# A change to a kernel

A Trainium2 kernel in raw Bass for eight cores. Each change is traced through the code before it is run; then its result is given, and at the end why.

## The inputs

From the reference program:

~~~python
kernel_name = 'mk_adaln_attn_ffn_d1_seqx_r8_4dcc5e'
~~~

The reference program's inputs, by name, type and shape, before any split over the cores:

~~~text
x: float32 [2, 512, 128]
cond_1024: float32 [2, 128]
L0_cond_Wx: float32 [128, 512]
L0_cond_Wh: float32 [128, 512]
L0_cond_b: float32 [512]
L0_attn_W_qkv: float32 [128, 384]
L0_attn_b_qkv: float32 [384]
L0_attn_ln_w: float32 [128]
L0_attn_ln_b: float32 [128]
L0_cond2_W_z: float32 [128, 128]
L0_cond2_U_z: float32 [128, 128]
L0_cond2_C_z: float32 [128, 128]
L0_cond2_b_z: float32 [128]
L0_cond2_W_r: float32 [128, 128]
L0_cond2_U_r: float32 [128, 128]
L0_cond2_C_r: float32 [128, 128]
L0_cond2_b_r: float32 [128]
L0_cond2_W: float32 [128, 128]
L0_cond2_U: float32 [128, 128]
L0_cond2_C: float32 [128, 128]
L0_cond2_b: float32 [128]
L0_ffn_gate: float32 [128, 8]
L0_ffn_W1: float32 [8, 128, 256]
L0_ffn_b1: float32 [8, 256]
L0_ffn_W2: float32 [8, 256, 128]
L0_ffn_b2: float32 [8, 128]
~~~

## The kernel

This version passes the check below. Parts that the changes do not touch are left out, as marked.

~~~python
from contextlib import ExitStack
import numpy as np
import concourse.bass as bass
from concourse import mybir
F32 = mybir.dt.float32
BF16 = mybir.dt.bfloat16
F16 = mybir.dt.float16
I32 = mybir.dt.int32
ALU = mybir.AluOpType
ACT = mybir.ActivationFunctionType
AX = mybir.AxisListType
CORES = 8
B, T, D = 2, 512, 128
QUARTERS = CORES // B
CH = T // QUARTERS
NCH = T // CH
# ... lines 17 to 20 left out
LN_EPS = 1e-5
NE, HID = 8, 256
KH = HID // 128
PARTS = 3
LSTM_ROUGH, LSTM_SWEEPS = 6, 13
GRU_ROUGH, GRU_SWEEPS = 8, 16
# ... lines 27 to 34 left out
def recurrent_kernel(nc: bass.Bass, t_in, out: bass.AP):
    with ExitStack() as ctx:
        def sb(name, shape, dt=F32):
            return ctx.enter_context(nc.sbuf_tensor(name, shape, dt))
        def sem(name):
            return ctx.enter_context(nc.semaphore(name))
# ... lines 41 to 45 left out
        BROWS = 96
        wx_x = sb("wx_x", [128, 4 * D + T])
        wx, xT = wx_x[:, 0:4 * D], wx_x[:, 4 * D:4 * D + T]
# ... lines 49 to 53 left out
        lnw, lnb = small[:, LNW:LNW + 1], small[:, LNB:LNB + 1]
        gate_w = small[:, GATE:GATE + NE]
        unit_rows = small[:, BIAS:BIAS + D]
        own_at = sb("own_at", [1, 1], I32)
# ... lines 58 to 62 left out
        qkv, gu, gc, gx = (rest[:, n * 3 * D:(n + 1) * 3 * D] for n in range(4))
        wv = sb("wv", [128, D])
        gu_neg = sb("gu_neg", [128, 3 * D], BF16)
        u_neg = sb("u_neg", [128, D])
# ... lines 67 to 72 left out
        bias_parts = sb("bias_parts", [BROWS, D], BF16)
        bias_all = sb("bias_all", [BROWS, D])
        NBIAS, GRU_BIAS, QKV_BIAS = 10, 4, 7
        gate_rows = sb("gate_rows", [BROWS, NBIAS])
        pick_gate = sb("pick_gate", [BROWS, NBIAS, CH], BF16)
# ... lines 78 to 82 left out
        neg_half = sb("neg_half", [128, NCH])
        mask = sb("mask", [128, WIDE])
        v_mean = sb("v_mean", [128, 2])
        x_lnb = sb("x_lnb", [128, T])
# ... lines 87 to 100 left out
        g_rz16 = sb("g_rz16", [128, NCH, 3, CH], F16)
        g_keep16 = g_rz16[:, :, 2, :]
        g_cand16 = sb("g_cand16", [128, NCH, CH], F16)
        g_new16 = sb("g_new16", [128, NCH, CH], F16)
        l_d = [sb(f"l_d{p}", [128, T + 1], BF16) for p in range(2)]
# ... lines 106 to 112 left out
        g_d = [sb(f"g_d{p}", [128, T + 1 + p * CH], BF16) for p in range(2)]
        own_change = g_d[1][:, T + 1:T + 1 + CH]
        g_all_d = sb("g_all_d", [128, NCH, CH], F16)
        g_rz = sb("g_rz", [128, NCH, 2, CH])
        g_keep = sb("g_keep", [128, NCH, CH])
        g_rh = [sb(f"g_rh{p}", [128, NCH, CH]) for p in range(2)]
        g_cand = sb("g_cand", [128, NCH, CH])
# ... lines 120 to 123 left out
        square_sum = sb("square_sum", [128, NCH])
        var_eps = sb("var_eps", [128, NCH])
        rstd = sb("rstd", [128, NCH])
        normed = sb("normed", [128, NCH, D])
        x2T = sb("x2T", [128, T])
# ... lines 129 to 135 left out
        shares = sb("shares", [128, NE])
        top = sb("top", [128, 8])
        struck = sb("struck", [128, NE])
        gates = sb("gates", [128, NE])
        gates_T = sb("gates_T", [NE, 128])
# ... lines 141 to 147 stand in the diff
        ps = ctx.enter_context(nc.psum_tensor("ps", [128, 8, 512], F32))
        G_BANK = NCH
        def l_pre(j, g, n=1):
            return ps[:, j, g * CH:(g + n) * CH]
        def g_pre(j, g):
            return ps[:, j, 0:CH] if g == 0 else ps[:, G_BANK + j, 2 * (g - 1) * CH:(2 * g - 1) * CH]
# ... lines 154 to 161 left out
        def attn(j, lo, n=CH, rows=128):
            return ps[0:rows, j, lo:lo + n]
        cond_rows_pre = ps[0:BROWS, G_BANK + NCH - 1, 0:D]
        GAP_BANK, GAP_UNITS = 5, 4
        UNIT_AT = [(GAP_BANK, u) for u in range(GAP_UNITS)] + [(bank, at) for bank in range(4) for at in (1, 2, 3)]
        UNIT_GROUPS = [(0, 4), (4, 7), (7, 10), (10, 13), (13, 16)]
        def units_pre(lo, hi):
            bank, at = UNIT_AT[lo]
            return ps[:, bank, at * CH:(at + hi - lo) * CH]
        ROWS_AT = [(6, 0), (7, 0), (0, 0), (1, 0), (5, 0), (2, 0), (3, 0), (6, 1)]
        GROUPS_FOR_ROWS = [1, 1, 2, 3, 3, 4, 5, 5]
        def expert_rows(e):
            bank, at = ROWS_AT[e]
            return ps[:, bank, at * D:(at + 1) * D]
        logits, fixed_rows, most_row = ps[:, 4, 3 * D:3 * D + NE], ps[:, 4, 2 * D:3 * D], ps[0:1, 7, D:2 * D]
        gates_T_pre = ps[0:NE, GAP_BANK, D:2 * D]
        wx16_ready, x16_ready, x16_neg_ready = sem("wx16_ready"), sem("x16_ready"), sem("x16_neg_ready")
        first_in, x_in, wh_in, small_in = sem("first_in"), sem("x_in"), sem("wh_in"), sem("small_in")
# ... lines 180 to 185 stand in the diff
        stage_sems = []
        def stage_sem(name):
            stage_sems.append(sem(name))
            return stage_sems[-1]
        qkv_pre, qkv_ready = stage_sem("qkv_pre"), stage_sem("qkv_ready")
        s_pre, s_ready, o_pre = stage_sem("s_pre"), stage_sem("s_ready"), stage_sem("o_pre")
        sq_ready, var_ready, rstd_ready = stage_sem("sq_ready"), stage_sem("var_ready"), stage_sem("rstd_ready")
        norm_step_dve, norm_step, normT_pre, x2_ready = stage_sem("norm_step_dve"), stage_sem("norm_step"), stage_sem("normT_pre"), stage_sem("x2_ready")
# ... lines 194 to 200 left out
        fixed_rows_pre, own_consts, w1_cast = stage_sem("fixed_rows_pre"), sem("own_consts"), sem("w1_cast")
        stored = stage_sem("stored")
        GATE_STEPS = 6
        moved_ready, most_pre, settled_step = stage_sem("moved_ready"), stage_sem("most_pre"), stage_sem("settled_step")
        sweep_sems = []
        def sweep_sem(name):
            sweep_sems.append(sem(name))
# ... lines 208 to 210 left out
        l_h_ready, l_d_ready, l_guess_ready = sweep_sem("l_h_ready"), sweep_sem("l_d_ready"), sweep_sem("l_guess_ready")
        g_r_pre, g_z_pre, g_keep_ready = sweep_sem("g_r_pre"), sweep_sem("g_z_pre"), sweep_sem("g_keep_ready")
        g_r_ready, g_z_ready = sweep_sem("g_r_ready"), sweep_sem("g_z_ready")
        g_rh_ready, g_cand_pre, g_cand_ready = sweep_sem("g_rh_ready"), sweep_sem("g_cand_pre"), sweep_sem("g_cand_ready")
        g_new_ready, g_h_ready, g_d_ready = sweep_sem("g_new_ready"), sweep_sem("g_h_ready"), sweep_sem("g_d_ready")
        g_guess_ready = sweep_sem("g_guess_ready")
        l_all_d_ready, g_all_d_ready = sweep_sem("l_all_d_ready"), sweep_sem("g_all_d_ready")
        arrived, go = sem("arrived"), [sem("go0"), sem("go1")]
        block = ctx.enter_context(nc.Block())
        def wait(eng, s, count):
            if count > 0:
                eng.wait_ge(s, count)
        def both_at_once(k, rough):
            return TWO_GATES_FROM <= k < rough
        def kept(eng, s, k0, rough):
            k = k0 + s // NCH
            if both_at_once(k, rough):
                eng.wait_ge(g_z_ready, s + 1)
            else:
                eng.wait_ge(g_keep_ready, s + 1 - ((rough - TWO_GATES_FROM) * NCH if rough and k >= rough else 0))
        def nth(s, k0, first):
            return s + 1 - max(0, first - k0) * NCH
# ... lines 233 to 254 left out
        def general_path(eng, stages, skip=None, before=None):
# ... lines 256 to 262 left out
                if skip:
                    branch.branch_hint(skip)
            with nc.body(redo, valid_engines=[eng.engine]):
                stages()
                eng.br(done)
# ... lines 268 to 274 stand in the diff
            def load(dst, src, s):
                sp.dma_start(dst, src).then_inc(s, 16)
            load(wx_x[:, 0:FIRST_COLS], t_in["wx_x"][:, 0:FIRST_COLS], first_in)
            load(wx_x[:, FIRST_COLS:], t_in["wx_x"][:, FIRST_COLS:], x_in)
            sp.wait_ge(first_in, 16)
            load(wh[:, :], t_in["Wh"], wh_in)
            sp.wait_ge(wh_in, 16)
            load(rest[:, :], t_in["rest"], rest_in)
            sp.wait_ge(rest_in, 16)
            w1_in = t_in["W1"].rearrange("e d (k h) -> d e k h", k=KH)
            w2_in = t_in["W2"].rearrange("e (k p) d -> p e k d", p=128)
            for n in range(FFN_PIECES):
                part = slice(n * NE // FFN_PIECES, (n + 1) * NE // FFN_PIECES)
# ... lines 288 to 309 left out
        def _(pool):
# ... lines 311 to 315 left out
            for x in l_d + g_d + g_rough + [l_h, g_h]:
# ... lines 317 to 321 left out
            pool.memset(neg_half[:, :], -0.5)
# ... lines 323 to 333 left out
                pool.wait_ge(pool_step, n[0])
            pool.wait_ge(small_in, 16)
            for g in range(3):
                at = cond_rows[:, g, GRU_BIAS + g:BROWS:BROWS // PARTS]
                link(pool.tensor_scalar(at, at, cond, None, ALU.add))
# ... lines 339 to 349 stand in the diff
                full_sweeps(pool, lambda k, n: None, L_PEELED, lambda side: barrier(pool, side))
                barrier(pool, 0)
                inv_deviation()
                barrier(pool, 1)
                full_sweeps(pool, lambda k, n: None, G_PEELED, lambda side: barrier(pool, side))
            general_path(pool, stages)
        @block.scalar
        def _(act):
            act.dma_start(small[:, :], t_in["small"]).then_inc(small_in, 16)
            def lstm(k0, n, rough=0, beside={}):
                for s in range(n + LAG):
                    k, j = k0 + s // NCH, s % NCH
                    if s in beside:
                        beside[s]()
                    ifo, cell = (l_ifo16, l_g16) if k < rough else (l_ifo, l_g)
                    if s < n:
                        act.wait_ge(l_pre_ready, s + 1)
                        act.activation(cell[:, j, :], l_pre(j, 3), ACT.Tanh).then_inc(l_g_ready, 1)
                    if s >= LAG:
                        before, i = k0 + (s - LAG) // NCH, (s - LAG) % NCH
                        tc = l_tc16 if before < rough else l_tc
                        act.wait_ge(l_c_ready, s - LAG + 1)
                        act.activation(tc[:, i, :], l_c[:, i * CH:(i + 1) * CH], ACT.Tanh).then_inc(l_tc_ready, 1)
                    if s < n:
                        act.activation(ifo[:, j, :, :].rearrange("p g t -> p (g t)"), l_pre(j, 0, 3),
                                       ACT.Sigmoid).then_inc(l_ifo_ready, 1)
# ... lines 376 to 378 left out
                               ACT.Copy).then_inc(qkv_ready, 1)
            def attention(first=0, beside=None):
                def square(j):
                    act.wait_ge(o_pre, j + 1)
                    wait(act, sq_ready, j)
# ... lines 384 to 412 stand in the diff
                        act.activation(rz[:, j, 0, :], g_pre(j, 0), ACT.Sigmoid).then_inc(g_r_ready, 1)
                        act.wait_ge(g_z_pre, s + 1)
                        if both_at_once(k, rough):
                            act.activation(g_rz16[:, j, 1:3, :].rearrange("p g t -> p (g t)"), g_both_updates(j),
                                           ACT.Sigmoid).then_inc(g_z_ready, 1)
                        else:
                            act.activation(rz[:, j, 1, :], g_pre(j, 1), ACT.Sigmoid).then_inc(g_z_ready, 1)
                            act.activation(keep[:, j, :], g_pre(j, 1), ACT.Sigmoid, scale=-1.0).then_inc(g_keep_ready, 1)
                    if s in beside:
                        beside[s]()
            def experts(at, steps=0):
                def units(group):
                    lo, hi = UNIT_GROUPS[group]
                    act.wait_ge(hid_pre, group + 1)
                    act.activation(hidden[:, lo:hi, :].rearrange("p u t -> p (u t)"), units_pre(lo, hi),
                                   ACT.Relu).then_inc(hid_ready, 1)
                wait(act, g_h_ready, steps)
                act.activation(h_own[:, :], g_h[:, bass.ds(at + 1, CH)], ACT.Copy).then_inc(h_own_ready, 1)
# ... lines 431 to 433 left out
                act.activation(shares[:, :], shifted[:, :], ACT.Sigmoid, bias=first_lead[:, 0:1],
                               scale=2.0).then_inc(shares_ready, 1)
# ... lines 436 to 440 left out
            def own_x2(at):
                act.wait_ge(x2_ready, NCH)
                act.activation(x2_own[:, :], x2T[:, bass.ds(at, CH)], ACT.Copy).then_inc(x2_own_ready, 1)
            def guarded_base():
                act.wait_ge(base_ready, 1)
                act.activation(base_guard[:, :], h_base[:, :], ACT.Copy, scale=GUARD).then_inc(base_guard_ready, 1)
            def w1_rounded(i):
                def step():
                    if i == 0:
                        act.wait_ge(ffn_in, 16 * (FFN_LOADS + 1))
                    act.activation(w1_guard[:, i, :], w1[:, i, :], ACT.Copy, scale=1.0 / GUARD).then_inc(w1_cast, 1)
# ... lines 452 to 458 left out
            def input_negative():
                act.wait_ge(rest_in, 16)
                act.activation(gx_neg[:, :], gx[:, D:2 * D], ACT.Copy, scale=-1.0).then_inc(neg_ready, 1)
            def pick_negative():
                act.wait_ge(gates_picked, 1)
                act.activation(pick_neg[:, :], pick_gate[:, GRU_BIAS + 1, :], ACT.Copy, scale=-1.0).then_inc(neg_ready, 1)
# ... lines 465 to 467 left out
            def own_offset():
# ... lines 469 to 471 left out
            at, = offset
# ... lines 473 to 476 left out
            def stages():
# ... lines 478 to 483 left out
                full_sweeps(act, gru, G_PEELED, lambda side: barrier(act, side))
# ... lines 485 to 487 left out
        def _(dve):
# ... lines 489 to 503 left out
            dve.tensor_copy(x16[:, 0:CH], xT[:, 0:CH]).then_inc(x16_ready, 1)
            dve.tensor_copy(wx16[:, 2 * D:4 * D], wx[:, 2 * D:4 * D]).then_inc(wx16_ready, 1)
            dve.wait_ge(x_in, 16)
            dve.tensor_copy(x16[:, CH:T], xT[:, CH:T]).then_inc(x16_ready, 1)
            dve.wait_ge(x16_ready, 2)
            dve.tensor_scalar(x16_neg[:, :], x16[:, :], -1.0, None, ALU.mult).then_inc(x16_neg_ready, 1)
            dve.wait_ge(small_in, 16)
            dve.tensor_copy(cond16[:, :], cond).then_inc(prep_step, 1)
            dve.tensor_copy(bias_parts[:, :], bias).then_inc(prep_step, 1)
            dve.wait_ge(prep_step, 2)
            dve.tensor_tensor(bias_rest[:, :], bias, bias_parts[:, :], ALU.subtract).then_inc(prep_step, 1)
            def lstm(k0, n, rough=0, beside={}):
                for s in range(n + LAG):
# ... lines 517 to 519 left out
                    if s >= LAG:
                        dve.wait_ge(l_tc_ready, s - LAG + 1)
                        if before < rough:
                            state = l_rough[before % 3][:, i * CH + 2:(i + 1) * CH + 2]
                            dve.tensor_tensor(state, l_ifo16[:, i, 2, :], l_tc16[:, i, :], ALU.mult).then_inc(l_h_ready, 1)
                        else:
                            state = l_h[:, i * CH + 1:(i + 1) * CH + 1]
                            dve.tensor_tensor(state, l_ifo[:, i, 2, :], l_tc[:, i, :], ALU.mult).then_inc(l_h_ready, 1)
                    if s < n:
                        dve.wait_ge(l_ifo_ready, s + 1)
                        dve.wait_ge(l_g_ready, s + 1)
                        dve.tensor_tensor(ig[:, j, :], ifo[:, j, 0, :], cell[:, j, :], ALU.mult).then_inc(l_ig_ready, 1)
                    if s >= LAG and before >= rough:
                        change = l_d[before % 2][:, i * CH + 1:(i + 1) * CH + 1]
                        dve.wait_ge(l_h_ready, s - LAG + 1)
                        if before:
                            dve.wait_ge(l_guess_ready, nth(s - LAG, k0, max(1, rough)))
                            dve.tensor_tensor(change, state, l_guess(i), ALU.subtract).then_inc(l_d_ready, 1)
                        else:
                            dve.tensor_copy(change, state).then_inc(l_d_ready, 1)
# ... lines 540 to 545 left out
                    if s < n:
                        dve.wait_ge(l_ig_ready, s + 1)
                        if j:
                            wait(dve, l_c_ready, s)
                        dve.tensor_tensor_scan(l_c[:, j * CH:(j + 1) * CH], ifo[:, j, 1, :], ig[:, j, :],
                                               l_c[:, j * CH - 1:j * CH] if j else 0.0, ALU.mult,
                                               ALU.add).then_inc(l_c_ready, 1)
            def prep(ins):
                ins.then_inc(prep_step, 1)
            def bias_second():
                dve.wait_ge(prep_step, BIAS_REST)
                prep(dve.tensor_copy(bias_parts[0:64, :], bias_rest[0:64, :]))
            def bias_third():
                dve.wait_ge(prep_step, BIAS_REST + 1)
# ... lines 560 to 563 left out
            def wh_negative():
                dve.wait_ge(prep_step, WH_PART0)
                prep(dve.tensor_scalar(wh_neg[:, :], wh_parts[:, 0, :], -1.0, None, ALU.mult))
            HALVES = [slice(0, 2 * D), slice(2 * D, 4 * D)]
            def wh_left(half):
                def step():
                    at = HALVES[half]
                    prep(dve.tensor_tensor(wh_rest[:, at], wh[:, at], wh_parts[:, 0, at], ALU.subtract))
                return step
            def wh_second():
                dve.wait_ge(prep_step, WH_REST)
                prep(dve.tensor_copy(wh_parts[:, 1, :], wh_rest[:, :]))
            def wh_third(half):
                def step():
                    at = HALVES[half]
                    dve.wait_ge(prep_step, WH_PART1)
                    prep(dve.tensor_tensor(wh_parts[:, 2, at], wh_rest[:, at], wh_parts[:, 1, at], ALU.subtract))
                return step
            def value_sum():
                dve.wait_ge(rest_in, 16)
# ... lines 584 to 586 left out
            def means():
                dve.wait_ge(prep_step, BIAS_SUM)
# ... lines 589 to 591 left out
            def centred():
                dve.wait_ge(prep_step, BIAS_MEAN)
                prep(dve.tensor_scalar(wv[:, :], qkv[:, 2 * D:3 * D], v_mean[:, 0:1], None, ALU.subtract))
            def all_biases():
                dve.wait_ge(cond_rows_sum, 1)
                prep(dve.scalar_tensor_tensor(out=bias_all[:, :], in0=bias, scalar=v_mean[0:BROWS, 1:2], in1=cond_rows_pre,
                                              op0=ALU.subtract, op1=ALU.add))
            def bias_step(n):
                def step():
                    dve.wait_ge(prep_step, BIAS_ALL + n)
                    if n == 0:
                        prep(dve.tensor_copy(bias_parts[:, :], bias_all[:, :]))
                    elif n == 1:
                        prep(dve.tensor_tensor(bias_rest[:, :], bias_all[:, :], bias_parts[:, :], ALU.subtract))
                    elif n == 2:
                        prep(dve.tensor_copy(bias_parts[0:64, :], bias_rest[0:64, :]))
                    else:
                        prep(dve.tensor_tensor(bias_parts[0:32, :], bias_rest[0:32, :], bias_parts[0:32, :], ALU.subtract))
                return step
            def gu_first():
                prep(dve.tensor_copy(gu_parts[:, 0, :], gu))
            def gu_negative():
                dve.wait_ge(prep_step, GU_PART0)
                prep(dve.tensor_scalar(gu_neg[:, :], gu_parts[:, 0, :], -1.0, None, ALU.mult))
            def gu_left():
                prep(dve.tensor_tensor(gu_rest[:, :], gu[:, 0:2 * D], gu_parts[:, 0, 0:2 * D], ALU.subtract))
            def gu_second():
                dve.wait_ge(prep_step, GU_REST)
                prep(dve.tensor_copy(gu_parts[:, 1, 0:2 * D], gu_rest[:, :]))
# ... lines 621 to 667 stand in the diff
                add_x(3)
            def own_state(at):
                dve.tensor_copy(h_base[:, :], g_h[:, bass.ds(at + 1, CH)]).then_inc(base_ready, 1)
            def gru(k0, n, rough=0, own_at=None, beside={}):
                def reset_state(s):
                    k, j = k0 + s // NCH, s % NCH
                    rz, states = (g_rz16 if k < rough else g_rz), (g_rough[(k - 1) % 3] if k <= rough else g_h)
                    rh = (g_rh16 if k < rough else g_rh)[k % 2]
                    dve.wait_ge(g_r_ready, s + 1)
                    dve.tensor_tensor(rh[:, j, :], rz[:, j, 0, :], states[:, j * CH:(j + 1) * CH],
                                      ALU.mult).then_inc(g_rh_ready, 1)
                def candidate_share(s):
                    k, j = k0 + s // NCH, s % NCH
                    rz, cand, new = (g_rz16, g_cand16, g_new16) if k < rough else (g_rz, g_cand, g_new)
                    dve.wait_ge(g_z_ready, s + 1)
                    dve.wait_ge(g_cand_ready, s + 1)
                    dve.tensor_tensor(new[:, j, :], rz[:, j, 1, :], cand[:, j, :], ALU.mult).then_inc(g_new_ready, 1)
                def new_state(s):
                    k, j = k0 + s // NCH, s % NCH
                    keep, new, h = (g_keep16, g_new16, g_rough[k % 3]) if k < rough else (g_keep, g_new, g_h)
                    kept(dve, s, k0, rough)
                    dve.wait_ge(g_new_ready, s + 1)
                    if j:
                        wait(dve, g_h_ready, s)
                    if rough and s == (BASE_SWEEP + 1) * NCH:
                        dve.wait_ge(base_ready, 1)
                    dve.tensor_tensor_scan(h[:, j * CH + 1:(j + 1) * CH + 1], keep[:, j, :], new[:, j, :],
                                           h[:, j * CH:j * CH + 1] if j else 0.0, ALU.mult, ALU.add).then_inc(g_h_ready, 1)
                def state_change(s):
                    k, j = k0 + s // NCH, s % NCH
                    at = slice(j * CH + 1, (j + 1) * CH + 1)
                    dve.wait_ge(g_h_ready, s + 1)
                    if k:
                        dve.wait_ge(g_guess_ready, nth(s, k0, max(1, rough)))
                        dve.tensor_tensor(g_d[k % 2][:, at], g_h[:, at], g_guess(j), ALU.subtract).then_inc(g_d_ready, 1)
                    else:
                        dve.tensor_copy(g_d[k % 2][:, at], g_h[:, at]).then_inc(g_d_ready, 1)
# ... lines 705 to 722 left out
                if rough:
                    dve.wait_ge(base_guard_ready, 1)
                    dve.wait_ge(g_h_ready, n)
                    dve.scalar_tensor_tensor(out=own_change, in0=g_h[:, bass.ds(own_at + 1, CH)], scalar=GUARD,
                                             in1=base_guard[:, :], op0=ALU.mult, op1=ALU.subtract).then_inc(own_change_ready, 1)
            def token_gates():
# ... lines 729 to 738 left out
                dve.scalar_tensor_tensor(out=gates[:, :], in0=struck[:, :], scalar=BELOW_LOGITS, in1=shares[:, :],
                                         op0=ALU.is_lt, op1=ALU.mult).then_inc(gate_step, 1)
                dve.wait_ge(gate_step, GATE_STEPS)
            def begin(e, total):
                dve.wait_ge(out_pre, e + 1)
                dve.tensor_scalar(total, expert_rows(e), gates[:, e:e + 1], None, ALU.mult).then_inc(sums_ready, 1)
            def add(e, total):
                dve.wait_ge(out_pre, e + 1)
                dve.scalar_tensor_tensor(out=total, in0=expert_rows(e), scalar=gates[:, e:e + 1], in1=total,
                                         op0=ALU.mult, op1=ALU.add).then_inc(sums_ready, 1)
            def weighted_sum(beside=((), (), ())):
                begin(0, sums[:, :])
                begin(1, sums_odd[:, :])
                for step in beside[0]:
                    step()
                dve.wait_ge(sums_ready, 1)
                add(2, sums[:, :])
                dve.wait_ge(sums_ready, 2)
                add(3, sums_odd[:, :])
                dve.wait_ge(fixed_rows_pre, 1)
                dve.wait_ge(sums_ready, 4)
                dve.tensor_tensor(sums_odd[:, :], fixed_rows, sums_odd[:, :], ALU.add).then_inc(sums_ready, 1)
                dve.wait_ge(sums_ready, 3)
                add(4, sums[:, :])
                for step in beside[1]:
                    step()
                dve.wait_ge(sums_ready, 5)
                add(5, sums_odd[:, :])
                for step in beside[2]:
                    step()
                dve.wait_ge(sums_ready, 6)
                add(6, sums[:, :])
                dve.wait_ge(sums_ready, 8)
                dve.tensor_tensor(sums[:, :], sums[:, :], sums_odd[:, :], ALU.add).then_inc(sums_ready, 1)
                dve.wait_ge(sums_ready, 9)
                add(NE - 1, sums[:, :])
# ... lines 775 to 786 stand in the diff
                    at = slice(j * CH + 1, (j + 1) * CH + 1)
                    dve.wait_ge(g_h_ready, GRU_SWEEPS * NCH)
                    dve.wait_ge(g_guess_ready, (GRU_SWEEPS - GRU_ROUGH) * NCH)
                    dve.tensor_tensor(g_d[(GRU_SWEEPS - 1) % 2][:, at], g_h[:, at], g_guess(j),
                                      ALU.subtract).then_inc(g_d_ready, 1)
# ... lines 792 to 800 stand in the diff
            def all_settled():
                dve.wait_ge(settled_step, 2)
                dve.tensor_scalar(settled[:, :], worst[:, :], SETTLED, None, ALU.is_le).then_inc(settled_step, 1)
            offset = []
            def own_offset():
# ... lines 806 to 815 stand in the diff
            weighted_sum([[early_gru_changes, most_moved], [worst_moved], [all_settled]])
            def stages():
                barrier(dve, 1)
                full_sweeps(dve, lstm, L_PEELED, lambda side: barrier(dve, side))
                barrier(dve, 0)
                attention()
                barrier(dve, 1)
                full_sweeps(dve, gru, G_PEELED, lambda side: barrier(dve, side))
                own_state(at)
# ... lines 825 to 828 left out
        def _(pe):
            def mm(out_, lhsT, rhs, start=False):
                return pe.matmul(out_, lhsT, rhs, start=start, stop=True, skip_group_check=True)
# ... lines 832 to 845 left out
            def exact_x(s):
                g, j = divmod(s, NCH)
                at, tokens = slice(g * D, (g + 1) * D), slice(j * CH, (j + 1) * CH)
# ... lines 849 to 855 left out
            def lstm(k0, n, rough=0):
                for s in range(n):
                    k, j = k0 + s // NCH, s % NCH
                    lo = j * CH
# ... lines 860 to 881 left out
                    elif k <= rough:
                        if s == NCH:
                            pe.wait_ge(l_g_ready, 1)
                            pe.wait_ge(l_ifo_ready, 1)
                            pe.wait_ge(prep_step, LSTM_BIAS)
                            gate_biases(0)
                            pe.wait_ge(prep_step, WH_PART0)
# ... lines 889 to 894 left out
                        if s in COND_AT:
                            gate = COND_AT.index(s)
                            if gate == 0:
                                pe.wait_ge(consts_ready, 1)
                                pe.wait_ge(cond_rows_ready, 1)
                                pe.wait_ge(rest_in, 16)
# ... lines 901 to 903 left out
                        for g in range(4):
                            if FIRST_EXACT_AT[g] == s:
                                pe.wait_ge(prep_step, WH_NEG)
# ... lines 907 to 910 left out
                        if s == rough * NCH:
                            pe.wait_ge(prep_step, WH_PART2)
# ... lines 913 to 922 left out
                        if k == rough:
                            if j == NCH - 1:
                                pe.wait_ge(prep_step, BIAS_ALL)
                            mm(l_guess(j), ident16[:, :], new[:, lo + 2:lo + 2 + CH], start=True).then_inc(l_guess_ready, 1)
                    else:
                        wait(pe, l_d_ready, nth(s - NCH, k0, rough))
                        d = l_d[(k - 1) % 2]
                        for g in range(4):
                            for part in range(1 if rough else PARTS):
                                ins = mm(l_pre(j, g), wh_parts[:, part, g * D:(g + 1) * D], d[:, lo:lo + CH])
                        if rough and k == LSTM_SWEEPS - 1:
# ... lines 934 to 938 left out
                        ins = mm(l_guess(j), ident16[:, :], d[:, lo + 1:lo + 1 + CH], start=(k == 1))
# ... lines 940 to 942 left out
            def keep_busy(count):
                for _ in range(count):
                    mm(ps[:, 0, :], warm_rhs[:, 0:128], warm_rhs[:, :], start=True)
            def gru_constants(j):
# ... lines 947 to 954 stand in the diff
                    states = l_h[:, 1 + j * CH:1 + (j + 1) * CH]
                    wait(pe, l_ifo_ready, last - (NCH - 1 - j))
                    wait(pe, l_g_ready, last - (NCH - 1 - j))
                    mm(attn(j, 0), bias_parts[:, :], pick_gate[:, QKV_BIAS, :], start=True)
                    mm(attn(j, CH), bias_parts[:, :], pick_gate[:, QKV_BIAS + 1, :])
                    mm(attn(j, 2 * CH), pick_gate[:, QKV_BIAS + 2, :], bias_parts[:, :])
                    wait(pe, l_h_ready, last - (NCH - 1 - j))
                    mm(attn(j, 0), qkv[:, 0:D], states)
                    mm(attn(j, CH), qkv[:, D:2 * D], states)
                    mm(attn(j, 2 * CH), states, wv[:, :]).then_inc(qkv_pre, 1)
                def scores(j):
                    pe.wait_ge(qkv_ready, j + 1)
                    ins = mm(attn(j, 0), qkv_chunks[:, j, 1, :], qkv_chunks[:, j, 0, :], start=True)
                    if j:
                        ins = mm(attn(j, CH, SPAN), qkv_chunks[:, j - 1, 1, :], qkv_chunks[:, j, 0, 0:SPAN])
                    ins.then_inc(s_pre, 1)
                def rows(j):
                    pe.wait_ge(s_ready, j + 1)
                    ins = mm(attn(j, 0, D), sT[:, j, 0:CH], qkv_chunks[:, j, 2, :], start=True)
                    if j:
# ... lines 975 to 998 stand in the diff
            def units_base(u):
                return mm(units_pre(u, u + 1), w1[:, u, :], h_base[:, :])
            IN_LOOP = range(GAP_UNITS, NE * KH)
            def units_early(s):
                u = s - (GRU_ROUGH * NCH + 1) + IN_LOOP[0]
                if u in IN_LOOP:
                    pe.wait_ge(g_r_ready, s + 1)
                    units_bias(u)
                u = s - ((BASE_SWEEP + 2) * NCH + 1) + IN_LOOP[0]
                if u in IN_LOOP:
                    if u == IN_LOOP[0]:
                        pe.wait_ge(base_ready, 1)
                        pe.wait_ge(ffn_in, 16 * (FFN_LOADS + 1))
                    pe.wait_ge(g_r_ready, s + 1)
                    units_base(u)
            def gru(k0, n, rough=0, early=NCH):
# ... lines 1015 to 1033 stand in the diff
                            if g == 1 and k == rough:
                                mm(g_guess(j), ident16[:, :], new[:, lo + 1:lo + 1 + CH]).then_inc(g_guess_ready, 1)
                            ins = rough_change(k, rough, g_pre(j, g), gu_parts, gu_neg, g, new[:, lo:lo + CH],
                                               old[:, lo:lo + CH] if k > 1 else None)
                            if g == 1 and both_at_once(k, rough):
                                ins = mm(g_neg_update(j), gu_neg[:, D:2 * D], new[:, lo:lo + CH])
                                if k > TWO_GATES_FROM:
                                    ins = mm(g_neg_update(j), gu_parts[:, 0, D:2 * D], old[:, lo:lo + CH])
                            ins.then_inc(gate_pre, 1)
                    elif s < n:
                        wait(pe, g_d_ready, nth(s - NCH, k0, rough))
                        d = g_d[(k - 1) % 2]
                        for g, gate_pre in enumerate((g_r_pre, g_z_pre)):
                            if g == 1:
                                mm(g_guess(j), ident16[:, :], d[:, lo + 1:lo + 1 + CH]).then_inc(g_guess_ready, 1)
                            for part in range(1 if rough else PARTS):
                                ins = mm(g_pre(j, g), gu_parts[:, part, g * D:(g + 1) * D], d[:, lo:lo + CH])
                            if rough and k == GRU_SWEEPS - 1:
                                pe.wait_ge(g_all_d_ready, j + 1)
                                for part in range(1, PARTS):
                                    ins = mm(g_pre(j, g), gu_parts[:, part, g * D:(g + 1) * D], g_all_d[:, j, :])
                            ins.then_inc(gate_pre, 1)
                    if s:
                        k, j = k0 + (s - 1) // NCH, (s - 1) % NCH
                        if k:
                            kept(pe, s - 1, k0, rough)
                            if 1 < k <= rough:
                                mm(g_pre(j, 2), gu_neg[:, 2 * D:3 * D], g_rh16[(k - 1) % 2][:, j, :])
                            elif k > 1:
                                mm(g_pre(j, 2), u_neg[:, :], g_rh[(k - 1) % 2][:, j, :])
                            pe.wait_ge(g_rh_ready, nth(s - 1, k0, 1))
                            if k < rough:
                                ins = mm(g_pre(j, 2), gu_parts[:, 0, 2 * D:3 * D], g_rh16[k % 2][:, j, :])
                            else:
                                ins = mm(g_pre(j, 2), gu[:, 2 * D:3 * D], g_rh[k % 2][:, j, :])
                            ins.then_inc(g_cand_pre, 1)
                    if rough and s < n:
                        units_early(s)
                    if rough and NCH <= s < 2 * NCH:
                        i = (s + 1) % NCH
                        pe.wait_ge(neg_ready, 2)
                        pe.wait_ge(g_cand_ready, s - 2)
# ... lines 1076 to 1080 left out
            def experts(steps=0, changes=0, beside=None):
                def last_reads(bank):
                    chunk = bank - NCH
                    pe.wait_ge(g_cand_ready, steps - (NCH - 1 - chunk))
# ... lines 1085 to 1101 left out
                def changed_units(group):
                    lo, hi = UNIT_GROUPS[group]
# ... lines 1104 to 1112 left out
                if steps:
                    pe.wait_ge(g_r_ready, steps)
                    for group in range(1, len(UNIT_GROUPS)):
                        changed_units(group)
                def expert(e):
                    pe.wait_ge(hid_ready, GROUPS_FOR_ROWS[e])
                    if e < 2:
                        wait(pe, g_d_ready, changes and changes - 1 + e)
# ... lines 1121 to 1144 left out
            pe.wait_ge(rest_in, 16)
# ... lines 1146 to 1149 left out
            def stages():
# ... lines 1151 to 1155 left out
                full_sweeps(pe, gru, G_PEELED, lambda side: barrier(pe, side))
                experts()
            general_path(pe, stages, skip)
def kernel(**inputs):
# ... lines 1160 to 1179 left out
    for core in range(CORES):
# ... lines 1181 to 1183 left out
        own_at = np.full((D, 1), q, np.float32)
# ... lines 1185 to 1197 left out
~~~

## The check

Each version is built for the chip and then run in the instruction-level simulator with its race detector on. The run must end, and the outputs must be finite and agree with the reference within bounds. A version can fail by a data race, a semaphore race, a deadlock, NaN or inf, wrong values, a read of memory that it has not written, or a refusal by the build. The simulator fills memory that was never written with NaN and refuses most reads of bytes that still belong to an earlier tile.

## Change 1, to the kernel above

~~~diff
--- before.py
+++ after.py
@@ -141,7 +141,7 @@
         hidden = sb("hidden", [128, NE * KH, CH])
         sums = sb("sums", [128, D])
         sums_odd = sb("sums_odd", [128, D])
-        moved = sb("moved", [128, NCH + 2])
+        moved = sb("moved", [128, 3])
         most = sb("most", [128, 1])
         worst = sb("worst", [1, 1])
         settled = sb("settled", [1, 1], I32)
@@ -180,6 +180,7 @@
         rest_in, ffn_in = sem("rest_in"), sem("ffn_in")
         cond_rows_ready, cond_rows_sum = sem("cond_rows_ready"), sem("cond_rows_sum")
         prep_step, neg_ready = sem("prep_step"), sem("neg_ready")
+        x_lnb_ready, u_neg_ready = sem("x_lnb_ready"), sem("u_neg_ready")
         warm_ready, warm_set = sem("warm_ready"), sem("warm_set")
         pool_step, consts_ready = sem("pool_step"), sem("consts_ready")
         setup_step, gates_picked = sem("setup_step"), sem("gates_picked")
@@ -268,7 +269,7 @@
             nc.switch_bb(done)
         BIAS_REST, LSTM_BIAS, WH_PART0, WH_NEG, WH_REST, WH_PART1, WH_PART2 = 3, 5, 6, 7, 9, 10, 12
         BIAS_SUM, BIAS_MEAN, WV, BIAS_ALL, BIAS_SPLIT = 14, 16, 17, 18, 22
-        GU_PART0, GU_NEG, X_LNB, GU_REST, GU_PART1, GU_PART2, U_NEG = 23, 24, 25, 26, 27, 28, 29
+        GU_PART0, GU_NEG, GU_REST, GU_PART1, GU_PART2 = 23, 24, 25, 26, 27
         @block.sync
         def _(sp):
             FFN_PIECES = FFN_LOADS // 2
@@ -339,11 +340,15 @@
             pool.drain().then_inc(cond_rows_ready, 1)
             pool.tensor_scalar(own_at[:, :], small[0:1, OWN_AT:OWN_AT + 1], float(CH), None, ALU.mult)
             pool.drain().then_inc(own_consts, 1)
+            pool.wait_ge(x_in, 16)
+            pool.tensor_scalar(x_lnb[:, :], xT, lnb, None, ALU.add).then_inc(x_lnb_ready, 1)
+            pool.wait_ge(rest_in, 16)
+            pool.tensor_scalar(u_neg[:, :], gu[:, 2 * D:3 * D], -1.0, None, ALU.mult).then_inc(u_neg_ready, 1)
             def inv_deviation():
-                for half in range(2):
-                    at = slice(half * NCH // 2, (half + 1) * NCH // 2)
-                    pool.wait_ge(var_ready, half + 1)
-                    pool.tensor_tensor(rstd[:, at], var_eps[:, at], neg_half[:, at], ALU.pow).then_inc(rstd_ready, 1)
+                for j in range(NCH):
+                    pool.wait_ge(var_ready, j + 1)
+                    pool.tensor_tensor(rstd[:, j:j + 1], var_eps[:, j:j + 1], neg_half[:, j:j + 1],
+                                       ALU.pow).then_inc(rstd_ready, 1)
             inv_deviation()
             def stages():
                 barrier(pool, 1)
@@ -384,29 +389,34 @@
                     act.activation(squares[:, :], attn(j, 0), ACT.Square,
                                    accum_out=square_sum[:, j:j + 1]).then_inc(sq_ready, 1)
                 def scale(j):
-                    act.wait_ge(rstd_ready, j // 2 + 1)
+                    act.wait_ge(rstd_ready, j + 1)
                     act.activation(normed[:, j, :], attn(j, 0), ACT.Copy, scale=rstd[:, j:j + 1]).then_inc(norm_step, 1)
                 for j in range(first, NCH):
                     take_qkv(j)
                 square(0)
                 square(1)
-                if beside:
-                    beside()
                 scale(0)
                 square(2)
                 square(3)
+                if beside:
+                    beside()
                 scale(2)
             def gru(k0, n, rough=0, beside={}):
                 for s in range(n + 2):
-                    if 0 <= s - 2 < n:
+                    if 0 <= s - 2 < n and k0 + (s - 2) // NCH:
                         k, i = k0 + (s - 2) // NCH, (s - 2) % NCH
                         cand = g_cand16 if k < rough else g_cand
-                        if k:
-                            act.wait_ge(g_cand_pre, nth(s - 2, k0, 1))
-                        else:
-                            act.wait_ge(g_z_pre, s - 1)
+                        act.wait_ge(g_cand_pre, nth(s - 2, k0, 1))
                         act.activation(cand[:, i, :], g_pre(i, 2), ACT.Tanh).then_inc(g_cand_ready, 1)
-                    if s < n:
+                    if s < n and k0 + s // NCH == 0:
+                        rz, keep, cand = (g_rz16, g_keep16, g_cand16) if rough else (g_rz, g_keep, g_cand)
+                        act.wait_ge(g_z_pre, s + 1)
+                        act.activation(rz[:, s, 1, :], g_pre(s, 1), ACT.Sigmoid).then_inc(g_z_ready, 1)
+                        act.activation(cand[:, s, :], g_pre(s, 2), ACT.Tanh).then_inc(g_cand_ready, 1)
+                        act.activation(keep[:, s, :], g_pre(s, 1), ACT.Sigmoid, scale=-1.0).then_inc(g_keep_ready, 1)
+                        act.wait_ge(g_r_pre, s + 1)
+                        act.activation(rz[:, s, 0, :], g_pre(s, 0), ACT.Sigmoid).then_inc(g_r_ready, 1)
+                    elif s < n:
                         k, j = k0 + s // NCH, s % NCH
                         rz, keep = (g_rz16, g_keep16) if k < rough else (g_rz, g_keep)
                         act.wait_ge(g_r_pre, s + 1)
@@ -621,47 +631,42 @@
             def gu_third():
                 dve.wait_ge(prep_step, GU_PART1)
                 prep(dve.tensor_tensor(gu_parts[:, 2, 0:2 * D], gu_rest[:, :], gu_parts[:, 1, 0:2 * D], ALU.subtract))
-            def u_negative():
-                prep(dve.tensor_scalar(u_neg[:, :], gu[:, 2 * D:3 * D], -1.0, None, ALU.mult))
-            def x_and_lnb():
-                dve.wait_ge(x_in, 16)
-                prep(dve.tensor_scalar(x_lnb[:, :], xT, lnb, None, ALU.add))
             PREPARE = {0: bias_second, 1: bias_third, 2: wh_rounded, 3: wh_negative, 4: wh_left(0), 5: wh_left(1),
                        7: wh_second, 9: wh_third(0), 11: wh_third(1), 13: value_sum, 14: bias_sum, 15: means, 17: centred,
                        22: all_biases, 23: bias_step(0), 24: bias_step(1), 25: bias_step(2), 26: bias_step(3)}
-            PREPARE_GRU = [gu_first, gu_negative, x_and_lnb], [gu_left, gu_second, gu_third, u_negative]
-            def attention(beside=((), (), ())):
+            PREPARE_GRU = {0: gu_left, 1: gu_second, 2: gu_third}
+            def attention(beside=((), ())):
                 def masked(j):
                     n = WIDE if j else CH
                     dve.wait_ge(s_pre, j + 1)
                     dve.tensor_tensor(sT[:, j, 0:n], attn(j, 0, n), mask[:, 0:n], ALU.mult).then_inc(s_ready, 1)
-                def variance(half):
-                    at = slice(half * NCH // 2, (half + 1) * NCH // 2)
-                    dve.wait_ge(sq_ready, (half + 1) * NCH // 2)
-                    dve.tensor_scalar(var_eps[:, at], square_sum[:, at], 1.0 / D, LN_EPS, ALU.mult, ALU.add).then_inc(var_ready, 1)
+                def variance(j):
+                    dve.wait_ge(sq_ready, j + 1)
+                    dve.tensor_scalar(var_eps[:, j:j + 1], square_sum[:, j:j + 1], 1.0 / D, LN_EPS, ALU.mult,
+                                      ALU.add).then_inc(var_ready, 1)
                 def scale(j):
-                    dve.wait_ge(rstd_ready, j // 2 + 1)
+                    dve.wait_ge(rstd_ready, j + 1)
                     dve.tensor_scalar(normed[:, j, :], attn(j, 0), rstd[:, j:j + 1], None, ALU.mult).then_inc(norm_step_dve, 1)
                 def add_x(j):
                     at = slice(j * CH, (j + 1) * CH)
                     dve.wait_ge(normT_pre, j + 1)
                     dve.scalar_tensor_tensor(out=x2T[:, at], in0=attn(j, 0), scalar=lnw, in1=x_lnb[:, at],
                                              op0=ALU.mult, op1=ALU.add).then_inc(x2_ready, 1)
+                masked(0)
                 for step in beside[0]:
                     step()
-                masked(0)
                 masked(1)
+                masked(2)
+                variance(0)
+                masked(3)
+                variance(1)
                 for step in beside[1]:
                     step()
-                variance(0)
-                masked(2)
-                masked(3)
-                for step in beside[2]:
-                    step()
                 scale(1)
-                variance(1)
-                dve.wait_ge(prep_step, X_LNB)
+                variance(2)
+                dve.wait_ge(x_lnb_ready, 1)
                 add_x(0)
+                variance(3)
                 add_x(1)
                 scale(3)
                 add_x(2)
@@ -775,12 +780,11 @@
             def largest_change(column, of):
                 dve.tensor_reduce(moved[:, column:column + 1], of, AX.X, ALU.max,
                                   apply_absolute_value=True).then_inc(moved_ready, 1)
-            def lstm_change(j):
-                def step():
-                    largest_change(j, l_d[(LSTM_SWEEPS - 1) % 2][:, j * CH + 1:(j + 1) * CH + 1])
-                return step
+            def lstm_changes():
+                dve.wait_ge(l_d_ready, (LSTM_SWEEPS - LSTM_ROUGH) * NCH)
+                largest_change(0, l_d[(LSTM_SWEEPS - 1) % 2][:, 1:])
             def most_moved():
-                dve.wait_ge(moved_ready, NCH + 2)
+                dve.wait_ge(moved_ready, 3)
                 dve.tensor_reduce(most[:, :], moved[:, :], AX.X, ALU.max).then_inc(settled_step, 1)
             def last_changes():
                 for j in (NCH - 2, NCH - 1):
@@ -792,9 +796,9 @@
             def late_gru_changes():
                 dve.wait_ge(g_d_ready, (GRU_SWEEPS - GRU_ROUGH) * NCH)
                 dve.wait_ge(own_change_ready, 1)
-                largest_change(NCH, g_d[(GRU_SWEEPS - 1) % 2][:, 2 * CH + 1:])
+                largest_change(1, g_d[(GRU_SWEEPS - 1) % 2][:, 2 * CH + 1:])
             def early_gru_changes():
-                largest_change(NCH + 1, g_d[(GRU_SWEEPS - 1) % 2][:, 1:2 * CH + 1])
+                largest_change(2, g_d[(GRU_SWEEPS - 1) % 2][:, 1:2 * CH + 1])
             def worst_moved():
                 dve.wait_ge(most_pre, 1)
                 dve.tensor_reduce(worst[:, :], most_row, AX.X, ALU.max).then_inc(settled_step, 1)
@@ -806,10 +810,10 @@
                 dve.wait_ge(own_consts, 1)
                 offset.append(dve.value_load(own_at[0:1, 0:1], min_val=0, max_val=T - CH))
             lstm(0, LSTM_SWEEPS * NCH, LSTM_ROUGH, PREPARE)
-            attention(PREPARE_GRU + ([own_offset],))
+            attention(([gu_first, gu_negative, lstm_changes], [own_offset]))
             at, = offset
             skip = dve.mark_branch_hint_location()
-            gru(0, GRU_SWEEPS * NCH, GRU_ROUGH, own_at=at, beside={j + 1: lstm_change(j) for j in range(NCH)})
+            gru(0, GRU_SWEEPS * NCH, GRU_ROUGH, own_at=at, beside=PREPARE_GRU)
             last_changes()
             late_gru_changes()
             token_gates()
@@ -947,8 +951,10 @@
                 for g in (1, 2):
                     mm(g_pre(j, g), bias_parts[:, :], pick_gate[:, GRU_BIAS + g, :], start=(g == 1))
             def normed_columns(j):
-                pe.wait_ge(norm_step_dve, (j + 1) // 2)
-                pe.wait_ge(norm_step, j // 2 + 1)
+                if j % 2:
+                    pe.wait_ge(norm_step_dve, j // 2 + 1)
+                else:
+                    pe.wait_ge(norm_step, j // 2 + 1)
                 pe.transpose(attn(j, 0), normed[:, j, :], ident[:, :]).then_inc(normT_pre, 1)
             def attention(last, last_change, columns):
                 def queries_keys_values(j):
@@ -975,24 +981,23 @@
                         ins = mm(attn(j, 0, D, SPAN), sT[:, j, CH:WIDE], qkv_chunks[:, j - 1, 2, :])
                     ins.then_inc(o_pre, 1)
                 pe.wait_ge(prep_step, BIAS_SPLIT)
-                for j in range(NCH - 1):
-                    queries_keys_values(j)
+                queries_keys_values(0)
+                queries_keys_values(1)
                 scores(0)
+                queries_keys_values(2)
+                queries_keys_values(3)
                 scores(1)
-                queries_keys_values(NCH - 1)
                 rows(0)
+                scores(2)
                 rows(1)
-                scores(2)
                 scores(3)
-                wait(pe, l_d_ready, last_change)
-                gru_constants(0)
-                gru_constants(1)
                 rows(2)
                 rows(3)
+                wait(pe, l_d_ready, last_change)
+                for j in range(NCH):
+                    gru_constants(j)
                 for j in range(columns):
                     normed_columns(j)
-                gru_constants(2)
-                gru_constants(3)
             EARLY = NCH // 2
             def units_bias(u, start=False):
                 mm(units_pre(u, u + 1), unit_rows, ident[:, BROWS + u:BROWS + u + 1].broadcast_to([128, CH]), start)
@@ -1015,19 +1020,20 @@
                 for s in range(n + 1):
                     k, j = k0 + s // NCH, s % NCH
                     lo = j * CH
-                    if s == 1 and k == 0:
-                        for i in range(early, NCH):
-                            normed_columns(i)
+                    if k == 0 and 1 <= s <= NCH - early:
+                        normed_columns(early + s - 1)
                     if s < n and k == 0:
                         pe.wait_ge(x2_ready, j + 1)
-                        mm(g_pre(j, 0), bias_parts[:, :], pick_gate[:, GRU_BIAS, :], start=True)
-                        mm(g_pre(j, 0), gx[:, 0:D], x2T[:, lo:lo + CH]).then_inc(g_r_pre, 1)
                         for g in (1, 2):
                             ins = mm(g_pre(j, g), gx[:, g * D:(g + 1) * D], x2T[:, lo:lo + CH])
                         ins.then_inc(g_z_pre, 1)
+                        mm(g_pre(j, 0), bias_parts[:, :], pick_gate[:, GRU_BIAS, :], start=True)
+                        mm(g_pre(j, 0), gx[:, 0:D], x2T[:, lo:lo + CH]).then_inc(g_r_pre, 1)
                     elif s < n and k <= rough:
                         if j == 0 and k in (1, rough):
-                            pe.wait_ge(prep_step, GU_NEG if k == 1 else U_NEG)
+                            pe.wait_ge(prep_step, GU_NEG if k == 1 else GU_PART2)
+                            if k == 1:
+                                pe.wait_ge(u_neg_ready, 1)
                         pe.wait_ge(g_h_ready, s + 1 - NCH)
                         new, old = (g_rough[(k - n_before) % 3] for n_before in (1, 2))
                         for g, gate_pre in enumerate((g_r_pre, g_z_pre)):
~~~

### Trace

1. Hunks in order.
 - `moved` shrinks to 3 columns.
 - `x_lnb_ready` and `u_neg_ready` are added, and the prep constants are renumbered.
 - Pool now writes `x_lnb` and `u_neg`, and takes the inverse deviation per chunk.
 - ACT `scale` waits per chunk. In GRU sweep 0 the order becomes z, candidate, keep, r.
 - DVE attention is reordered with per-chunk variance, and the GRU prep moves into the `gru` beside steps.
 - `lstm_changes` becomes one reduction, and the `moved` columns are renumbered.
 - PE `normed_columns` waits by parity, the attention order changes, and all `gru_constants` follow the rows.
 - PE sweep 0 issues gates 1 and 2 before gate 0, and its k==1 and k==rough waits change.

2. `moved`. Writers are column 0 (`lstm_changes`), column 1 (late) and column 2 (early). `most_moved` waits for `moved_ready` 3, so all three columns are written. `lstm_changes` waits for `l_d_ready` (13-6)*4 = 28 and reads `l_d[0][:, 1:]`, which is T columns. This is in bounds and ordered.

3. Prep counts. `BIAS_SPLIT` is 22, `gu_first` gives 23 and `gu_negative` 24. In `gru`, `gu_left` gives 25, `gu_second` 26 and `gu_third` 27. `gu_second` waits for 25 and `gu_third` for 26. `gu_left` reads part 0, and `gu_negative` earlier waited for 23 on the same queue. PE waits for 24 at k==1 and for 27 at k==rough. The removed X_LNB and U_NEG increments leave no gap.

4. Pool operands. `x_lnb` reads `xT`, whose first columns come with `first_in` and the rest with `x_in`. SP waits for `first_in` only after issuing both loads, so does `x_in` 16 cover the first columns? They are separate DMAs, and DMA completion is not FIFO. `lnb` is covered by `small_in`. The old DVE code waited for `x_in` in `x_and_lnb` and had presumably met `first_in` before its first `xT` read; left-out DVE lines hold that wait. Pool's next wait is `rest_in`, whose load follows SP's wait on `first_in`, but it comes after the `x_lnb` instruction. Pool does wait earlier for `small_in`, which ACT loads independently. Whether a left-out Pool line or `cond_rows` dependence covers `first_in` is not visible. In time, those bytes land far earlier. All operands are in SBUF, which Pool can reach.

5. `u_neg` reads `gu`, guarded by `rest_in` 16. PE waits for `u_neg_ready` at k==1, before its first use at k>rough+0. This closes.

6. Attention progress. DVE runs masked(0), masked(1), masked(2), variance(0), masked(3), variance(1), scale(1). PE runs scores(0), scores(1), rows(0), scores(2), rows(1), scores(3), rows(2), rows(3). variance(0) needs `o_pre` 1, which needs only masked(0). ACT `scale(0)` needs `rstd_ready` 1. variance(2) needs square(2), whose `o_pre` 3 needs masked(2). add_x(0) needs transpose 0, whose `norm_step` 1 is ready. PE GRU s=1 issues transpose 2 and s=2 transpose 3. add_x(2) and add_x(3) follow these without needing the later steps. No cycle is found.

7. Banks in attention. Transpose j overwrites bank j. For j=1 it waits for `norm_step_dve` 1. The DVE scale(1) needed `rstd_ready` 2, which needed ACT square(1), so ACT's read is done. For j=2, `norm_step` 2 covers ACT's own reads; for j=3, `norm_step_dve` 2 does. These close. `gru_constants` write banks 4 to 7 after the unchanged `l_d_ready` wait.

8. GRU sweep 0 counts. ACT emits candidates for s=0..3, skips them at s=2..5, and at s=6 waits for `g_cand_pre` nth(4,0,1)=1. `g_cand_ready` still counts 1..4, then 5. The z and keep counts match too. PE signals z before r, and ACT waits in that order. No deadlock.

9. Which waits relied on the old order? Before, ACT s=2 ran the candidate of chunk 0 after r, z and keep of chunks 0 and 1. So `g_cand_ready` 1 implied r(0), r(1), keep(0) and keep(1), and `g_h_ready` 1 inherited that through `candidate_share(0)` and `new_state(0)`. Now ACT runs z(0), tanh(0), keep(0), r(0), z(1), tanh(1), keep(1), r(1).

10. PE at s=4 (k=1, j=0) runs `pe.wait_ge(g_h_ready, s + 1 - NCH)`, which is 1, then `rough_change` into `g_pre(0, 0)` = bank 0, columns 0:CH. ACT's r(0) reads that same region. Does `g_h_ready` 1 imply r(0)? `new_state(0)` waits for `g_keep_ready` 1 and `g_new_ready` 1. The latter needs `g_z_ready` 1 and `g_cand_ready` 1. All of these precede r(0) on ACT. `prep_step` 24 and `u_neg_ready` say nothing about it. `reset_state`, the DVE consumer of `g_r_ready`, belongs to k>=1 (`g_rh_ready` is counted from sweep 1). PE's `kept` first applies at s=5. So the printed waits leave PE's write of bank 0 unordered with ACT's read. Only a left-out DVE order placing candidate_share(1) before new_state(0) would close it.

11. Same at s=5: `g_h_ready` 2 implies keep(1), not r(1), while PE writes `g_pre(1, 0)` in bank 1 before its `kept` wait for `g_keep_ready` 5.

12. The block `if rough and NCH <= s < 2 * NCH` at s=4 gives i=1 and waits for `g_cand_ready` 2. That was after keep(1) and is now before it. Its left-out writes most likely fill the negated update of chunk 1, in bank 5, where keep(1) reads `g_pre(1, 1)`. `neg_ready` 2 could cover this if its ACT steps sit beside GRU s>=1; those lines are left out. From s=5 on, `g_keep_ready` 5 covers every keep of sweep 0.

13. In time, ACT has slack, since `new_state(0)` comes after add_x(3), which needs PE's s=2 transpose. The values would therefore likely be right, and only the missing order is at stake. PE writing a bank × quadrant while ACT reads it is a collision, as the Trainium skill's PSUM page states.

14. Weighing. Counts, shapes and progress all hold. The r sigmoid moved behind the signals that release its bank, leaving bank 0 at s=4 and bank 1 at s=5 without a printed edge. Bank 5 and Pool's early `xT` read are lesser suspects. The forecast is a data race on PSUM, tempered by the left-out DVE loop order.

Verdict before the run: it fails with a data race (chance of passing: 42 in 100).

### Result

The version failed with a data race.

~~~text
PsumBankConflict: PSUM bank conflict (core 0): PE WRITE(ps) and the earlier Activation READ(ps) both use PSUM bank 0, partitions 0-31, and nothing orders them: the earlier instruction is Activation instruction #175 and engine PE is only synchronized with Activation instructions through #174.
Prior Instruction I-589 : ACT Activation wait:S[g_r_pre]>=1 out=[dt.float16@g_rz16_set:[[1536, 128], [1, 128]]] in=[dt.float32@ps_set:[[4096, 128], [1, 128]], 0, 1, 0] func=ActivationFunctionType.Sigmoid  update:S[g_r_ready]++1
Current Instruction I-3877 :  PE Matmult wait:S[g_h_ready]>=1 out=[dt.float32@ps_set:[[4096, 128], [1, 128]]] in=[dt.float16@g_rough0_set:[[513, 128], [1, 128]], dt.bfloat16@gu_parts_set:[[1152, 128], [1, 128]]] start_tensor_calc=False stop_tensor_calc=True tile_size=(128, 128) tile_position=(0, 0)  update:S[g_r_pre]++1
~~~

## Trying a fix

Steps 9 to 11 found it: ACT #175 is r(0), I-589, behind keep(0) (likely #174); I-3877's `g_h_ready` 1 stops short of it. PE needs `g_r_ready` in sweep 1. Step 12's bank 5 suspect needs `g_keep_ready` 2.

~~~diff
--- before.py
+++ after.py
@@ -1036,4 +1036,6 @@
                                 pe.wait_ge(u_neg_ready, 1)
                         pe.wait_ge(g_h_ready, s + 1 - NCH)
+                        if k == 1:
+                            wait(pe, g_r_ready, s + 1 - NCH)
                         new, old = (g_rough[(k - n_before) % 3] for n_before in (1, 2))
                         for g, gate_pre in enumerate((g_r_pre, g_z_pre)):
@@ -1049,4 +1051,6 @@
                     elif s < n:
                         wait(pe, g_d_ready, nth(s - NCH, k0, rough))
+                        if k == 1:
+                            wait(pe, g_r_ready, s + 1 - NCH)
                         d = g_d[(k - 1) % 2]
                         for g, gate_pre in enumerate((g_r_pre, g_z_pre)):
@@ -1080,4 +1084,5 @@
                         pe.wait_ge(neg_ready, 2)
                         pe.wait_ge(g_cand_ready, s - 2)
+                        pe.wait_ge(g_keep_ready, 2)
                         mm(g_neg_update(i), bias_parts[:, :], pick_neg[:, :])
                         mm(g_neg_update(i), gx_neg[:, :], x2T[:, i * CH:(i + 1) * CH])
~~~

At s=4 to 7 PE waits for `g_r_ready` 1 to 4, the reset sigmoid of the very chunk it overwrites. `g_keep_ready` 2 puts keep(1) before the block at s=4. ACT's sweep 0 supplies both counts from matmuls PE issued earlier, so no cycle forms. Later sweeps keep r before keep. A remaining risk is a hidden fault after this point or in the left-out lines. Chance of passing: 84 in 100.

The patched version passed the check.

The pass confirms the missing edge at bank 0. The `g_r_ready` waits cure it and keep ACT's new order; PE gives up starting sweep 1 ahead of r(0) and r(1). At s=6 and 7 they add nothing, since `kept` at s=5 already covers sweep 0. No run tested the `g_keep_ready` hunk alone, and it rests on the left-out definition of `g_neg_update`, which says where those matmuls write; the full-path hunk is likewise unproven. The patched version was not run on a chip.

## Why change 1 failed

The deciding rule comes from the Trainium skill's PSUM page: two engines on one bank and quadrant must be ordered, since the hardware neither arbitrates nor stalls. Before the change ACT ran the first candidate after the reset reads of chunks 0 and 1, so PE's wait on `g_h_ready` covered them. Nothing holds a chip to the safe order: an overlap would collide and corrupt data.

The trace in hindsight. The forecast was right, and step 10 decided it. The result settles its doubt whether a left-out DVE order closes the gap: none did. Step 11's bank 1 pair is the same gap, not reported separately; the patched version covers it with `g_r_ready` 2. Step 12 rested on left-out writes. The patched version waits for `g_keep_ready` 2 there, but no run reported or tested that pair, so it stays likely only. Step 4 also rested on left-out lines; the patched version keeps Pool's `x_lnb` code unchanged and passes, so the check found no race there. Step 13's timing was a guess.

To carry over. When accesses to shared memory are reordered on one engine, list every wait on other engines that proved the moved access finished only because a later instruction on that queue signalled. Check that the signal still comes after the access, or that another wait orders the two.
